# A change to a kernel

A Trainium2 kernel in raw Bass. Each change is traced through the code before it is run; then its result is given, and at the end why.

## The inputs

From the reference program:

~~~python
kernel_name = 'mk_gnn_ffn_d2_gnn_r8_62f190'
~~~

The reference program's inputs, by name, type and shape:

~~~text
x: float32 [6250, 256]
src: int32 [100000]
dst: int32 [100000]
edge_attr_256: float32 [100000, 256]
L0_gnn_W_f: float32 [256, 128]
L0_gnn_a_src_f: float32 [4, 32]
L0_gnn_a_dst_f: float32 [4, 32]
L0_gnn_b_f: float32 [128]
L0_gnn_W_b: float32 [256, 128]
L0_gnn_a_src_b: float32 [4, 32]
L0_gnn_a_dst_b: float32 [4, 32]
L0_gnn_b_b: float32 [128]
L0_gnn_W_fuse: float32 [256, 256]
L0_gnn_b_fuse: float32 [256]
L0_gnn_gamma: float32 [256]
L0_gnn_beta: float32 [256]
L0_gnn_run_mean: float32 [256]
L0_gnn_run_var: float32 [256]
L0_ffn_Wg: float32 [256, 8]
L0_ffn_bg: float32 [8]
L0_ffn_W1: float32 [8, 256, 512]
L0_ffn_b1: float32 [8, 512]
L0_ffn_W2: float32 [8, 512, 256]
L0_ffn_b2: float32 [8, 256]
L1_gnn_Wq: float32 [256, 256]
L1_gnn_bq: float32 [256]
L1_gnn_Wk: float32 [256, 256]
L1_gnn_bk: float32 [256]
L1_gnn_Wv: float32 [256, 256]
L1_gnn_bv: float32 [256]
L1_gnn_We: float32 [256, 256]
L1_gnn_Ws: float32 [256, 256]
L1_gnn_bs: float32 [256]
L1_ffn_W_fx: float32 [256, 512]
L1_ffn_b_fx: float32 [512]
L1_ffn_W_x: float32 [256, 512]
L1_ffn_b_x: float32 [512]
L1_ffn_W_slice: float32 [64, 64]
L1_ffn_b_slice: float32 [64]
L1_ffn_W_q: float32 [64, 64]
L1_ffn_W_k: float32 [64, 64]
L1_ffn_W_v: float32 [64, 64]
L1_ffn_W_out: float32 [512, 256]
L1_ffn_b_out: float32 [256]
L1_ffn_temperature: float32 [1, 8, 1, 1]
~~~

## The kernel

This version passes the check below. Parts that the changes do not touch are left out, as marked.

~~~python
import concourse.bass as bass
from concourse import mybir
from contextlib import ExitStack
FP32 = mybir.dt.float32
BF16 = mybir.dt.bfloat16
I32 = mybir.dt.int32
ALU = mybir.AluOpType
ACT = mybir.ActivationFunctionType
AX = mybir.AxisListType
P = 128
N, D = 6250, 256
E = 100000
NI = -(-N // P)
NG, GT = 7, 7
assert NG * GT == NI
B = 8
T = 784
EP = P * T
NBLK = T // B
LO = 64
# ... lines 21 to 24 left out
TW = 136
BIG = 1.0e30
LN_EPS = BN_EPS = 1e-5
EXP = 8
HID = 512
PARTS = (2, 3, 2)
# ... lines 31 to 35 left out
class Chip:
    def semaphores(self, phase, prefix):
        made = []
        def semaphore(name):
            made.append(self.nc.alloc_semaphore(prefix + name))
            return made[-1]
        def clear():
            self.nc.clear_and_free_semaphores(made)
            self.nc.all_engine_barrier()
        phase.callback(clear)
        return semaphore
# ... lines 47 to 63 left out
def over_groups(eng, prepare, step):
    prepare(0, 0)
    with eng.Fori(0, NG // 2) as i:
# ... lines 67 to 72 stand in the diff
    return [(p0, 112), (112, p1)]
def one_hots(c, oh, ol, t0, k):
    nc = c.nc
    digit = lambda q, n: c.dig[:, k, q, bass.ds(t0, B)].unsqueeze(1).to_broadcast([P, n, B])
    nc.vector.tensor_tensor(oh, c.places[:], digit(0, P), ALU.is_equal)
    return nc.vector.tensor_tensor(ol, c.places[:, 0:LO, :], digit(1, LO), ALU.is_equal)
def ends_of_segments(c, v, hist, offs, tmp, junk, base, ends):
    tt, ts = c.nc.vector.tensor_tensor, c.nc.vector.tensor_scalar
# ... lines 81 to 96 left out
def count_targets(c):
    nc, A = c.nc, c.A
    U = 2
    key, rec = c.key, c.rec
    with ExitStack() as s:
        sb = lambda n, shape, dt=FP32: s.enter_context(nc.sbuf_tensor(n, shape, dt))
# ... lines 103 to 106 left out
        with ExitStack() as s1:
            sb1 = lambda n, shape, dt=FP32: s1.enter_context(nc.sbuf_tensor(n, shape, dt))
            sem = c.semaphores(s1, "h_")
            pb = lambda n: s1.enter_context(nc.psum_tensor(n, [P, 512], FP32))
# ... lines 111 to 114 left out
            junk, tot, offs = sb1("h_junk", [P, P]), sb1("h_tot", [P, 1]), sb1("h_offs", [P, 1])
            zeros = c.ar[:].rearrange("p t h -> p (t h)")
# ... lines 117 to 123 left out
            xln = sb1("t_xln", [P, GT, D])
# ... lines 125 to 129 left out
            kz, kld, made, used, hd, hc, off, bd, rz, wr, ids, rd, rw, vs = (sem(n) for n in (
# ... lines 131 to 142 left out
            def _(sp):
# ... lines 144 to 153 left out
                for p0, p1 in slices_of(0, P - 1):
                    sp.dma_start(c.x[p0:p1, :], x[p0 * NI:p1 * NI, :].rearrange("(p i) d -> p (i d)", i=NI)).then_inc(x_in, 16)
# ... lines 156 to 164 left out
                for a in c.st:
                    sp.dma_start(a[0:EP, :].rearrange("(p t) w -> p (t w)", p=P), zeros).then_inc(rz, 16)
                sp.wait_ge(rd, 1)
                sp.dma_start(c.rec_d.rearrange("(p t) w -> p t w", p=P), rec[:]).then_inc(rw, 16)
# ... lines 169 to 183 left out
            def _(v):
# ... lines 185 to 204 left out
                def count(n):
# ... lines 206 to 232 left out
            def _(act):
# ... lines 234 to 244 left out
                def turned(g):
# ... lines 246 to 263 left out
            def _(pe):
                pe.wait_ge(const_made, 1)
                nc.tensor.matmul(psH[:, 0:LO], c.zrow[:, 0:P], c.zrow[:, 0:LO], start=True, stop=False)
                def count(n):
# ... lines 268 to 351 left out
        def rank_pass(k, rec_out):
            with ExitStack() as s2:
                sb2 = lambda n, shape, dt=FP32: s2.enter_context(nc.sbuf_tensor(f"s{k}_{n}", shape, dt))
                sem = c.semaphores(s2, f"s{k}_")
                pb = lambda n, shape=(P, 512), dt=FP32: s2.enter_context(nc.psum_tensor(f"s{k}_{n}", list(shape), dt))
# ... lines 357 to 362 left out
                rank = sb2("rank", [P, 3, B])
# ... lines 364 to 376 left out
                def _(sp):
                    with when(sp):
                        sp.sem_inc(rows_free, U)
                        with sp.Fori(0, NBLK // U) as i:
                            for u in range(U):
                                sp.wait_ge(sct[u], (i + 1) * (16 * B))
                                sp.sem_inc(rows_free, 1)
# ... lines 384 to 429 left out
                def _(act):
                    with when(act):
                        with act.Fori(0, NBLK // U) as i:
                            for u in range(U):
                                blk = i * U + u
                                act.wait_ge(tp, blk + 1)
                                nc.scalar.activation(oht[:, u, :, :].rearrange("p j n -> p (j n)"), psT[u][:, :],
                                                     ACT.Copy).then_inc(tpc, 1)
                                for j in range(B // 2):
                                    act.wait_ge(hu, (blk + U) * (B // 2) + j)
                                    nc.scalar.activation(tab[:, j, :], psH[:, 0:LO], ACT.Copy).then_inc(tbc, 1)
# ... lines 441 to 473 left out
                def _(pool):
                    with when(pool):
                        with pool.Fori(0, NBLK // U) as i:
                            for u in range(U):
                                pool.wait_ge(pd, i * U + u + 1)
                                c.alone(pool)
                                for j in range(B):
                                    pool.indirect_dma_start(rec_out, bass.IndirectOffsetOnAxis(ap=pos[:, u, j:j + 1], axis=0),
                                                            row[:, u, j, :], None).then_inc(sct[u], 16)
                        for u in range(U):
                            pool.wait_ge(sct[u], 16 * B * (NBLK // U))
        rank_pass(0, c.rec_d)
def exchange(c, v, src, dst, k, j):
    tt = c.nc.vector.tensor_tensor
# ... lines 488 to 496 left out
        last = tt(large, lo, hi, ALU.max)
    elif j == 1 or groups == 1 or blocks == 2:
        split = lambda a: a.rearrange("p (m d g) j -> p m d g j", d=2, g=groups)
        whole = dst[:]
        turned = lambda at, step: bass.AP(whole.tensor, at, [whole.ap[0]] + [
# ... lines 502 to 504 left out
        last = tt(turned(j, n - j), trim(lo), trim(hi), ALU.max)
# ... lines 506 to 514 left out
        last = exchange(c, v, cur, other, k, 1 << e)
        cur, other = other, cur
    return cur, other, last
def target_logits(c):
    nc = c.nc
    tab = c.t1
    with ExitStack() as s:
        sb = lambda n, shape, dt=FP32: s.enter_context(nc.sbuf_tensor(f"a0_{n}", shape, dt))
        sem = c.semaphores(s, "a0_")
        val = sb("val", [P, T, 4])
        first = sb("first", [P, TW])
        rl, fg, vl = (sem(n) for n in ("rl", "fg", "vl"))
        block = s.enter_context(nc.Block())
        keys = c.rec[:, :, 0]
        @block.sync
        def _(sp):
            sp.dma_start(c.rec[:], c.rec_d.rearrange("(p t) w -> p t w", p=P)).then_inc(rl, 16)
            sp.dma_start(val[:], c.st[0][0:EP, :].rearrange("(p t) w -> p t w", p=P)).then_inc(vl, 16)
            sp.wait_ge(vl, 16)
        @block.gpsimd
        def _(pool):
            pool.wait_ge(rl, 16)
            c.alone(pool)
            pool.indirect_dma_start(first[:], None, tab, bass.IndirectOffsetOnAxis(ap=c.rec[:, 0, 0:1], axis=0)).then_inc(fg, 16)
            pool.wait_ge(fg, 16)
# ... lines 540 to 554 left out
def graph_passes(c):
# ... lines 556 to 561 left out
    with ExitStack() as s:
        sb = lambda n, shape, dt=FP32: s.enter_context(nc.sbuf_tensor(f"g_{n}", shape, dt))
        sem = c.semaphores(s, "g_")
# ... lines 565 to 576 left out
        spare = [s.enter_context(nc.psum_tensor(f"g_spare{n}", [P, 512], FP32)) for n in range(2)]
        oh, ol = sb("oh", [P, U, P, B], BF16), sb("ol", [P, U, LO, B], BF16)
        hist, tmp, base = sb("hist", [P, LO]), sb("tmp", [P, LO]), sb("base", [P, LO])
        junk, tot, offs, ends = sb("junk", [P, P]), sb("tot", [P, 1]), sb("offs", [P, 1]), sb("ends", [P, 2, LO], I32)
# ... lines 581 to 592 left out
        block = s.enter_context(nc.Block())
# ... lines 594 to 868 left out
def order_attributes(c):
    nc, A = c.nc, c.A
    U = 2
    with ExitStack() as s:
        sb = lambda n, shape, dt=FP32: s.enter_context(nc.sbuf_tensor("o_" + n, shape, dt))
        sem = c.semaphores(s, "o_")
        idx, rows = sb("idx", [P, U, B, 4], I32), sb("rows", [P, U, B, D])
        staged, so0, so1, g0, g1, free = (sem(n) for n in ("staged", "so0", "so1", "g0", "g1", "free"))
        so, got = [so0, so1], [g0, g1]
        block = s.enter_context(nc.Block())
        @block.gpsimd
        def _(pool):
            with pool.If(c.flag_on(pool) > 0):
                with pool.Fori(0, NBLK // U) as i:
                    for u in range(U):
                        pool.wait_ge(free, i * U + u + 1)
                        c.alone(pool)
                        nc.gpsimd.tensor_copy(idx[:, u], c.rec[:, bass.ds((i * U + u) * B, B), :]).then_inc(staged, 1)
                        pool.wait_ge(staged, i * U + u + 1)
                        c.alone(pool)
                        for j in range(B):
                            pool.indirect_dma_start(rows[:, u, j, :], None, A["edge_attr_256"],
                                                    bass.IndirectOffsetOnAxis(ap=idx[:, u, j, 2:3], axis=0)).then_inc(got[u], 16)
        @block.sync
        def _(sp):
            with sp.If(c.flag_on(sp) > 0):
                sp.sem_inc(free, U)
                with sp.Fori(0, NBLK // U) as i:
                    for u in range(U):
                        sp.wait_ge(got[u], (i + 1) * (16 * B))
                        sp.dma_start(c.ea_sorted.rearrange("(p t) w -> p (t w)", p=P)[:, bass.ds((i * U + u) * (B * D), B * D)],
                                     rows[:, u, :, :]).then_inc(so[u], 16)
                        sp.wait_ge(so[u], (i + 1) * 16)
                        sp.sem_inc(free, 1)
def edge_pass(c):
# ... lines 904 to 907 left out
    with ExitStack() as s:
        sb = lambda n, shape, dt=FP32: s.enter_context(nc.sbuf_tensor(f"e1_{n}", shape, dt))
        sem = c.semaphores(s, "e1_")
        pb = lambda n: s.enter_context(nc.psum_tensor(f"e1_{n}", [P, 512], FP32))
# ... lines 912 to 919 left out
        wv, before = sb("wv", [P, B, D]), sb("before", [P, D])
        st = sb("st", [P, U, B, SW])
        ld, gq0, gq1, eg0, eg1, used, exd, cwd, dnd, std, so0, so1, free, dump, tp, tcp, ep, ed = (
            sem(n) for n in ("ld", "gq0", "gq1", "eg0", "eg1", "used", "exd", "cwd", "dnd", "std", "so0",
                             "so1", "free", "dump", "tp", "tcp", "ep", "ed"))
# ... lines 925 to 928 left out
        block = s.enter_context(nc.Block())
        nrows = B // 2 * 16
        @block.sync
        def _(sp):
# ... lines 933 to 938 left out
            def load_attributes(b, u):
                at_ = bass.ds(b * (B * D), B * D)
                rows = lambda a: a.rearrange("(p t) w -> p (t w)", t=T)[:, at_]
# ... lines 942 to 1115 left out
def join_tails(c, layer, other_loads=None):
# ... lines 1117 to 1120 left out
    with ExitStack() as s:
        sb = lambda n, shape, dt=FP32: s.enter_context(nc.sbuf_tensor(f"j{layer}_{n}", shape, dt))
        sem = c.semaphores(s, f"j{layer}_")
        pb = lambda n: s.enter_context(nc.psum_tensor(f"j{layer}_{n}", [P, 512], FP32))
        nxt = sb("nxt", [P, nd], I32)
        last, opened, key, first, before = (sb(n, [P, nd]) for n in ("last", "open", "key", "first", "before"))
        same, pen = sb("same", [P, nd, P]), sb("pen", [P, nd, P])
# ... lines 1128 to 1130 left out
        none, nth, kidx, rowof, rowto = sb("none", [P, nd]), sb("nth", [P, 1]), sb("kidx", [P, nd], I32), sb("rowof", [P, nd], I32), sb("rowto", [P, nd], I32)
# ... lines 1132 to 1140 left out
        keyed, found, fetched, counted, weighed, powers, joined, stored = (sem(n) for n in (
            "keyed", "found", "fetched", "counted", "weighed", "powers", "joined", "stored"))
        block = s.enter_context(nc.Block())
        @block.sync
        def _(sp):
            sp.wait_ge(nz, 1)
            firsts = (c.rec_d.rearrange("(p t) w -> p t w", t=T)[:, 0, 0:1], c.first_s)
            for d in range(nd):
                with nc.allow_non_contiguous_dma("one word of each partition's first record"):
                    sp.dma_start(nxt[0:P - 1, d:d + 1], firsts[d][1:P, :]).then_inc(nl, 16)
            if other_loads is not None:
                other_loads(sp)
            sp.wait_ge(nl, 16 * nd)
# ... lines 1154 to 1245 left out
        def _(act):
            act.wait_ge(xd, 1)
            nc.scalar.activation(fac[:], fac[:], ACT.Exp).then_inc(fd, 1)
            act.wait_ge(weighed, 1)
            nc.scalar.activation(both[:].rearrange("p n d h -> p (n d h)"), both[:].rearrange("p n d h -> p (n d h)"),
                                 ACT.Exp).then_inc(powers, 1)
# ... lines 1252 to 1265 left out
def combine_directions(c):
    nc, A = c.nc, c.A
    HH, ROW = 4, P + 8
    with ExitStack() as s:
        sb = lambda n, shape, dt=FP32: s.enter_context(nc.sbuf_tensor(f"c0_{n}", shape, dt))
        sem = c.semaphores(s, "c0_")
        pb = lambda n: s.enter_context(nc.psum_tensor(f"c0_{n}", [P, 512], FP32))
        endn = sb("endn", [P, 2, NI], I32)
        rows, own = sb("rows", [P, 2, 2, GT, ROW]), sb("own", [P, 2, 2, GT, TW])
# ... lines 1275 to 1282 left out
        ends_in, ld, var_in, var_out, ready, shift, shifted = (sem(n) for n in (
# ... lines 1284 to 1286 left out
        block = s.enter_context(nc.Block())
# ... lines 1288 to 1309 left out
        def _(pool):
            pool.wait_ge(ends_in, 32)
            for g in range(NG):
                if g >= 2:
                    pool.wait_ge(used, g - 1)
                c.alone(pool)
                for d in range(2):
                    for j in range(GT):
                        pool.indirect_dma_start(rows[:, g % 2, d, j, :], None, c.state0[d][0:EP + 1, :],
                                                bass.IndirectOffsetOnAxis(ap=endn[:, d, g * GT + j:g * GT + j + 1], axis=0)
                                                ).then_inc(got[g % 2], 16)
# ... lines 1321 to 1379 left out
            def step(g, par, ahead):
                if ahead:
                    weigh(g + 1, 1 - par)
                fuse(g)
# ... lines 1384 to 1393 left out
            def step(g, par, ahead):
                if ahead:
                    exps(g + 1, 1 - par)
                for j in range(GT):
                    act.wait_ge(tr, g * GT + j + 1)
                    nc.scalar.activation(cT[:, :, j * P:(j + 1) * P],
                                         psT[j % 2][:, 0:2 * P].rearrange("p (k n) -> p k n", k=2), ACT.Copy).then_inc(tc, 1)
# ... lines 1401 to 1428 left out
def normalize_group(c, v, w, xln, g, vin, root, xr):
    layernorm_stats(c, v, w, lambda j: c.x[:, bass.ds((g * GT + j) * D, D)], GT, vin, root, g + 1)
    for j in range(GT):
        c.nc.vector.tensor_scalar(xln[:, j, 0:D], c.x[:, bass.ds((g * GT + j) * D, D)], w["mv"][:, j, 0:1],
                                  w["rstd"][:, j:j + 1], ALU.subtract, ALU.mult).then_inc(xr, 1)
# ... lines 1434 to 1448 left out
def experts(c):
# ... lines 1450 to 1452 left out
    with ExitStack() as s:
        sb = lambda n, shape, dt=FP32: s.enter_context(nc.sbuf_tensor("m_" + n, shape, dt))
        sem = c.semaphores(s, "m_")
        pb = lambda n: s.enter_context(nc.psum_tensor("m_" + n, [P, 512], FP32))
# ... lines 1457 to 1461 left out
        xln = part(0, 2 * GT * D).rearrange("p (u j d) -> p u j d", u=2, j=GT)
# ... lines 1463 to 1471 left out
        gate, rank = sb("gate", [P, GT, EXP]), sb("rank", [P, GT, EXP])
        gt, eq = sb("gt", [P, GT, EXP, EXP]), sb("eq", [P, GT, EXP, EXP])
        lower = sb("lower", [P, EXP, EXP])
        mask = [sb(f"mask{n}", [P, EXP, k * GT]) for n, k in enumerate(PARTS)]
        pref = [sb(f"pref{n}", [P, EXP, k * GT]) for n, k in enumerate(PARTS)]
        again = [sb(f"again{n}", [P, EXP, k * GT]) for n, k in enumerate(PARTS)]
        val = sb("val", [P, EXP, max(PARTS) * GT])
        top, both = sb("top", [P, max(PARTS) * GT]), sb("both", [P, max(PARTS) * GT])
        cnt, tilef, begin, base = (sb(n, [P, EXP]) for n in ("cnt", "tilef", "begin", "base"))
        tilei = sb("tilei", [P, EXP], I32)
        count_up = sb("count_up", [P, NT])
# ... lines 1483 to 1489 stand in the diff
        xtd, xtc, hd, hb, gl, htd, htc, yd, yb, fu = (sem(n) for n in (
            "xtd", "xtc", "hd", "hb", "gl", "htd", "htc", "yd", "yb", "fu"))
        sc, fg = [sem(f"sc{r}") for r in range(4)], [sem(f"fg{r}") for r in range(4)]
        lx, st = [sem(f"lx{r}") for r in range(R3)], [sem(f"st{r}") for r in range(R3)]
        block = s.enter_context(nc.Block())
        col = lambda i: c.x[:, i * D:(i + 1) * D]
        first_col = [sum(PARTS[:n]) * GT for n in range(len(PARTS) + 1)]
        part_of_tile = lambda t: max(n for n in range(len(PARTS)) if TILES[n] <= t)
        at_slot = lambda i, k: bass.IndirectOffsetOnAxis(ap=slot[:, i, k:k + 1], axis=0)
# ... lines 1499 to 1502 left out
        def _(sp):
            sp.dma_start(wg[:], A["L0_ffn_Wg"].rearrange("(k p) n -> p k n", p=P)).then_inc(ld, 16)
            sp.dma_start(bg[:], row_bcast(A["L0_ffn_bg"], 0, EXP)).then_inc(ld, 16)
# ... lines 1506 to 1512 left out
            def load(t):
                n = part_of_tile(t)
                if t == TILES[n]:
                    for r in range(4):
                        sp.wait_ge(sc[r], 32 * of_ring(first_col[n + 1], r, 4))
# ... lines 1518 to 1520 left out
            def store(t):
                sp.wait_ge(yb, t + 1)
                sp.dma_start(tile_rows(c.ys, t), rows_out[:, t % R3, :]).then_inc(st[t % R3], 16)
            sp.wait_ge(ldw, 64 * EXP)
            sp.wait_ge(md, NG)
# ... lines 1526 to 1535 left out
        def _(pool):
# ... lines 1537 to 1541 left out
            for n in range(len(PARTS)):
                nc.gpsimd.memset(again[n][:, :, 0:1], 0.0)
            nc.gpsimd.affine_select(out=lower[:], in_=lower[:], compare_op=ALU.is_gt, fill=0.0, base=0,
                                    pattern=[[1, EXP], [-1, EXP]], channel_multiplier=0).then_inc(lw, 1)
            for i in range(NI):
                pool.wait_ge(rowr, i + 1)
# ... lines 1548 to 1554 stand in the diff
                for i in range(first_col[n], first_col[n + 1]):
                    if i >= 4:
                        pool.wait_ge(fu, i - 3)
                        c.alone(pool)
                    for k in range(2):
                        pool.indirect_dma_start(got[:, i % 4, k, :], None, c.ys[n], at_slot(i, k)).then_inc(fg[i % 4], 16)
        @block.vector
        def _(v):
            tt, ts, copy = nc.vector.tensor_tensor, nc.vector.tensor_scalar, nc.vector.tensor_copy
            def normalize(g):
# ... lines 1565 to 1577 left out
                for j in js:
                    ts(xln[:, g % 2, j - g * GT, :], col(j), mv[:, j, 0:1], rstd[:, j:j + 1],
                       ALU.subtract, ALU.mult).then_inc(xr, 1)
            def choose(g):
# ... lines 1582 to 1598 left out
                ts(mask[n][:, :, o:o + GT].rearrange("p e i -> p i e"), rank[:], 1.5, None, ALU.is_lt).then_inc(md, 1)
            def slots(n):
# ... lines 1601 to 1639 left out
            def place(i):
                if i >= 4:
                    v.wait_ge(sc[i % 4], 32 * (i // 4))
                ts(placed[:, i % 4, :], col(i), mv[:, i, 0:1], rstd[:, i:i + 1], ALU.subtract, ALU.mult).then_inc(rowr, 1)
            def finish(i):
                v.wait_ge(fg[i % 4], 32 * (i // 4 + 1))
                tt(col(i), got[:, i % 4, 0, :], col(i), ALU.add)
                v.drain()
                tt(col(i), got[:, i % 4, 1, :], col(i), ALU.add).then_inc(fu, 1)
            v.wait_ge(lw, 1)
            v.wait_ge(ld, 32)
# ... lines 1651 to 1673 left out
            v.wait_ge(ready, len(PARTS))
            turned_rows(0)
            for t in range(NT + 2):
# ... lines 1677 to 1690 left out
                if t < NI - first_col[1]:
                    place(first_col[1] + t)
                for n in range(len(PARTS) - 1):
# ... lines 1694 to 1701 stand in the diff
            for g in range(NG):
                act.wait_ge(vin, g + 1)
                nc.scalar.activation(rstd[:, g * GT:(g + 1) * GT], rstd[:, g * GT:(g + 1) * GT], ACT.Sqrt).then_inc(root, 1)
# ... lines 1705 to 1721 left out
        def _(pe):
            mm, turn = nc.tensor.matmul, nc.tensor.transpose
            pe.wait_ge(ld, 32)
            def count(n):
                pe.wait_ge(cd, n + 1)
                mm(psHT[0][:, 0:EXP], c.triT[:], cnt[:], start=True, stop=True)
                mm(psHT[0][:, EXP:2 * EXP], c.one[:, 0:1].to_broadcast([P, P]), cnt[:], start=True, stop=True).then_inc(off, 1)
# ... lines 1729 to 1756 left out
            pe.wait_ge(ready, len(PARTS))
            expert = {}
            turn_rows(0)
            for t in range(NT + 2):
# ... lines 1761 to 1778 left out
                if t >= 2:
# ... lines 1780 to 1783 left out
                    for k in range(HC):
                        last = mm(psY[y % 2][:, 0:D], hT[:, y % 2, k, :], w2[:, bass.ds(expert[y] * (HC * D) + k * D, D)],
                                  start=(k == 0), stop=(k == HC - 1))
# ... lines 1787 to 1792 stand in the diff
        pb = lambda n: s.enter_context(nc.psum_tensor("q_" + n, [P, 512], FP32))
        wall, ball = sb("w", [P, 2, 4 * D]), sb("b", [P, 4 * D])
        w = {"stats": sb("st", [P, GT, 6]), "mv": sb("mv", [P, GT, 2]), "rstd": sb("rs", [P, GT])}
        xln, xT = sb("xln", [P, GT, D]), sb("xT", [P, 2, 2, GT * P])
        start, slots = sb("start", [P, NI], I32), sb("slots", [P, 3, NI], I32)
        some, rank, zeros, ids = (sb(n, [P, NI]) for n in ("some", "rank", "zeros", "ids"))
        tot, offs = sb("tot", [P, 1]), sb("offs", [P, 2])
        psN = pb("psN")
        qrow, kvrow, srow = sb("qrow", [P, 2, GT, D]), sb("kvrow", [P, 2, GT, 2 * D]), sb("srow", [P, GT, D])
        twice = sb("twice", [P, 2, GT, 2, D])
        psT = [pb("psT0"), pb("psT1")]
        psO = [[pb(f"psO{r}{n}") for n in range(2)] for r in range(2)]
        ld, vin, root, xr, tr, tc, mm, od, rows, st0, st1 = (sem(n) for n in (
            "ld", "vin", "root", "xr", "tr", "tc", "mm", "od", "rows", "st0", "st1"))
        starts_in, counted, summed, slots_made, numbered, twice_free, sc0, sc1, ends_in, turned = (sem(n) for n in (
            "starts_in", "counted", "summed", "slots_made", "numbered", "twice_free", "sc0", "sc1", "ends_in", "turned"))
# ... lines 1809 to 1814 stand in the diff
            for n, (wn, bn) in enumerate((("Wq", "bq"), ("Wk", "bk"), ("Wv", "bv"), ("Ws", "bs"))):
# ... lines 1816 to 1821 stand in the diff
            sp.sem_inc(st1, 16)
            def step(g, par, ahead):
                sp.wait_ge(rows, g + 1)
                sp.dma_start(c.kv.rearrange("(p i) w -> p (i w)", i=NI)[:, bass.ds(g * (2 * GT * D), 2 * GT * D)],
                             kvrow[:, par]).then_inc(st[par], 16)
            over_groups(sp, lambda g, par: None, step)
# ... lines 1828 to 1837 stand in the diff
            pool.wait_ge(slots_made, 1)
            for g in range(NG):
                for j in range(GT):
# ... lines 1841 to 1843 left out
                    pool.indirect_dma_start(pairs, at_slot(0, i), twice[:, g % 2, j, :, :].rearrange("p r d -> p (r d)"),
                                            None).then_inc(sc[g % 2], 16)
                    for n in range(1, 3):
                        pool.indirect_dma_start(c.q, at_slot(n, i), twice[:, g % 2, j, 0, :], None).then_inc(sc[g % 2], 16)
                if g:
                    pool.wait_ge(sc[1 - g % 2], 3 * GT * 16 * ((g - 1) // 2 + 1))
                    pool.sem_inc(twice_free, 1)
            pool.wait_ge(sc[(NG - 1) % 2], 3 * GT * 16 * ((NG - 1) // 2 + 1))
# ... lines 1852 to 1890 stand in the diff
                    prepare(g + 1, 1 - par)
                v.wait_ge(st[par], turns(g, par, 16))
                v.wait_ge(q_free, g + 1)
                for j in range(GT):
                    v.wait_ge(mm, g * GT + j + 1)
                    o = psO[j % 2]
                    tt(qrow[:, par, j, :], o[0][:, 0:D], ball[:, 0:D], ALU.add).then_inc(q_biased, 1)
# ... lines 1898 to 1909 stand in the diff
                act.wait_ge(vin, g + 1)
                nc.scalar.activation(w["rstd"][:], w["rstd"][:], ACT.Sqrt).then_inc(root, 1)
# ... lines 1912 to 1915 left out
            def prepare(g, par):
                root_of(g)
                for j in range(GT):
                    turned_rows(g, par, j)
            def step(g, par, ahead):
# ... lines 1921 to 1926 stand in the diff
                    act.wait_ge(q_biased, g * GT + j + 1)
                    last = nc.scalar.activation(twice[:, par, j, :, :], qrow[:, par, j, :].unsqueeze(1).to_broadcast([P, 2, D]),
                                                ACT.Copy, scale=float(C) ** -0.5)
                    last.then_inc(q_copied, 1)
# ... lines 1931 to 1943 stand in the diff
                    pe.wait_ge(tc, g * GT + j - 1)
                for k in range(2):
                    last = nc.tensor.transpose(psT[j % 2][:, k * P:(k + 1) * P], xln[:, j, k * P:(k + 1) * P], c.ident[:])
                last.then_inc(tr, 1)
# ... lines 1948 to 1953 stand in the diff
                    pe.wait_ge(od, g * GT + j + (1 if j else 2))
                    for n in range(2):
                        for k in range(2):
                            last = nc.tensor.matmul(psO[j % 2][n][:, :], xT[:, par, k, j * P:(j + 1) * P],
                                                    wall[:, k, n * 512:(n + 1) * 512], start=(k == 0), stop=(k == 1))
                    last.then_inc(mm, 1)
                    if ahead and j:
                        turn(g + 1, j - 1)
                if ahead:
# ... lines 1963 to 2012 stand in the diff
    nc, A = c.nc, c.A
    ones = D
    XW = D + 1
    with ExitStack() as s:
        sb = lambda n, shape, dt=FP32: s.enter_context(nc.sbuf_tensor("f_" + n, shape, dt))
        sem = c.semaphores(s, "f_")
# ... lines 2019 to 2026 left out
        ld = sem("ld")
        def loads(sp):
            f = "L1_ffn_"
            sp.dma_start(wx[:], A[f + "W_x"].rearrange("(k p) n -> p k n", p=P)).then_inc(ld, 16)
            sp.dma_start(wfx[:], A[f + "W_fx"].rearrange("(k p) n -> p k n", p=P)).then_inc(ld, 16)
            sp.dma_start(wsl[:], A[f + "W_slice"]).then_inc(ld, 16)
            for n, name in enumerate(("W_q", "W_k", "W_v")):
                sp.dma_start(wqkv[:, n, :], A[f + name]).then_inc(ld, 16)
            sp.dma_start(wout[:], A[f + "W_out"].rearrange("(h c) n -> c h n", c=SC)).then_inc(ld, 16)
            with nc.allow_non_contiguous_dma("biases one word per partition"):
                sp.dma_start(bx[:], A[f + "b_x"].rearrange("(h c) -> c h", c=SC)).then_inc(ld, 16)
            sp.dma_start(bsl[:], row_bcast(A[f + "b_slice"], 0, SG)).then_inc(ld, 16)
            sp.dma_start(bfx[:], A[f + "b_fx"].rearrange("(a n) -> a n", a=1).to_broadcast([SG, 512])).then_inc(ld, 16)
            sp.dma_start(bout[:], row_bcast(A[f + "b_out"], 0, D)).then_inc(ld, 16)
            sp.dma_start(temp[:], A[f + "temperature"].rearrange("a h b c -> a (h b c)").to_broadcast([P, SH])).then_inc(ld, 16)
            sp.dma_start(endn[:], c.ends[0][1][0:NI * P].rearrange("(p i) -> p i", i=NI)).then_inc(ld, 16)
        join_tails(c, 1, loads)
        with ExitStack() as s1:
# ... lines 2045 to 2050 left out
            def _(sp):
                sp.wait_ge(ld, 208)
            @block.tensor
            def _(pe):
                pe.wait_ge(ld, 208)
# ... lines 2056 to 2068 left out
            def _(act):
                act.wait_ge(t1, 1)
                for q in range(4):
                    last = nc.scalar.activation(wxT[:, 2 * q:2 * q + 2, :, :].rearrange("p a b c -> p (a b c)"),
                                                psA[q][0:SC, :], ACT.Copy)
                last.then_inc(t1c, 1)
            @block.vector
            def _(v):
                tt, ts = nc.vector.tensor_tensor, nc.vector.tensor_scalar
                v.wait_ge(ld, 208)
# ... lines 2079 to 2092 left out
        xln, xT = sb("xln", [P, 2, GT, XW]), sb("xT", [P, 2, GT * P])
        real = sb("real", [P, NI])
        sums = sb("sums", [P, SQ, XW])
        with ExitStack() as s2:
            sb2 = lambda n, shape, dt=FP32: s2.enter_context(nc.sbuf_tensor("f2_" + n, shape, dt))
# ... lines 2098 to 2105 left out
            ri, one, vin, root, xr, tr, tc, lg, lgd, ex, exd, wd, wr, wrc, acc, st, sd = (sem("2" + n) for n in (
# ... lines 2107 to 2113 left out
            def _(sp):
                sp.sem_inc(st[0], 16)
                sp.sem_inc(st[1], 16)
                def step(g, par, ahead):
                    sp.wait_ge(wrc, (g + 1) * GT)
                    sp.dma_start(c.wT[:, bass.ds(g * (SQ * GT * P), SQ * GT * P)], wtT[:, par]).then_inc(st[par], 16)
                over_groups(sp, lambda g, par: None, step)
                sp.wait_ge(st[0], 16 * (NG // 2 + 2))
                sp.wait_ge(st[1], 16 * (NG // 2 + 1))
            @block.gpsimd
            def _(pool):
                nc.gpsimd.iota(real[:], [[1, NI]], base=0, channel_multiplier=NI,
                               allow_small_or_imprecise_dtypes=True).then_inc(ri, 1)
                for g in range(NG):
                    if g >= 2:
                        pool.wait_ge(sent_used, g - 1)
                    c.alone(pool)
                    for j in range(GT):
                        pool.indirect_dma_start(sent[:, g % 2, j, :], None, c.state1[0:EP + 1, :], bass.IndirectOffsetOnAxis(
                            ap=endn[:, g * GT + j:g * GT + j + 1], axis=0)).then_inc(sent_in[g % 2], 16)
            @block.vector
            def _(v):
# ... lines 2136 to 2163 left out
                def prepare(g, par):
                    receive(g, par)
                    normalize_group(c, v, w, xln[:, par], g, vin, root, xr)
                    logits(g, par)
# ... lines 2168 to 2188 left out
            def _(act):
# ... lines 2190 to 2192 left out
                def prepare(g, par):
                    root_and_copies(c, act, w, g, vin, root, tr, tc, psT, xT)
                    exps(g, par)
                def step(g, par, ahead):
                    if ahead:
                        root_and_copies(c, act, w, g + 1, vin, root, tr, tc, psT, xT)
                    act.wait_ge(st[par], turns(g, par, 16))
                    for j in range(GT):
                        act.wait_ge(wr, g * GT + j + 1)
                        nc.scalar.activation(wtT[:, par, :, j * P:(j + 1) * P],
                                             psT[j % 2][:, :].rearrange("p (q n) -> p q n", q=SQ), ACT.Copy).then_inc(wrc, 1)
                    if ahead:
                        exps(g + 1, 1 - par)
                over_groups(act, prepare, step)
            @block.tensor
            def _(pe):
# ... lines 2209 to 2214 left out
                def prepare(g, par):
                    transposes(c, pe, xln[:, par], g, xr, tr, tc, psT)
                    for j in range(GT):
                        pe.wait_ge(tc, g * GT + j + 1)
                        pe.wait_ge(lgd, g * GT + j + (1 if j else 2))
                        for k in range(2):
                            last = mm(psL[j % 2][:, :], xT[:, k, j * P:(j + 1) * P], wc[:, k, :], start=(k == 0), stop=(k == 1))
                        last.then_inc(lg, 1)
# ... lines 2223 to 2245 left out
        with ExitStack() as s3:
# ... lines 2247 to 2316 left out
            def _(act):
                act.wait_ge(back, 5)
                nc.scalar.activation(f3(at[:]), f3(at[:]), ACT.Exp).then_inc(mv, 1)
            @block.vector
            def _(v):
# ... lines 2322 to 2346 left out
                tt(at[:], h3(ps[7][0:SG, :]), hsc(mx[:]), ALU.subtract).then_inc(back, 1)
# ... lines 2348 to 2362 left out
        with ExitStack() as s4:
# ... lines 2364 to 2367 left out
            def _(sp):
                full = (P - 1) * NI
                rows = c.out[0:full, :].rearrange("(p i) d -> p (i d)", i=NI)
                stores = 0
                for g in range(NG):
                    sp.wait_ge(od, (g + 1) * GT)
                    cols = slice(g * GT * D, (g + 1) * GT * D)
                    for p0, p1 in slices_of(0, P - 1):
                        sp.dma_start(rows[p0:p1, cols], c.x[p0:p1, cols]).then_inc(so, 16)
# ... lines 2377 to 2387 left out
            def _(pe):
                for g in range(NG):
                    pe.wait_ge(lw[g % 2], 16 * (g // 2 + 1))
                    for j in range(GT):
                        t = g * GT + j
                        if g:
                            pe.wait_ge(od, t - GT + 1)
                        for q in range(SQ):
                            last = nc.tensor.matmul(psO[j][:, 0:D], wtT[:, g % 2, q, j * P:(j + 1) * P], ow[:, q, :],
                                                    start=(q == 0), stop=(q == SQ - 1))
                        last.then_inc(mmd, 1)
            @block.vector
            def _(v):
                tt = nc.vector.tensor_tensor
                for g in range(NG):
                    xg = c.x[:, g * GT * D:(g + 1) * GT * D].rearrange("p (i d) -> p i d", d=D)
                    tt(xg, xg, bout[:].unsqueeze(1).to_broadcast([P, GT, D]), ALU.add)
                    v.drain()
                    for j in range(GT):
                        v.wait_ge(mmd, g * GT + j + 1)
                        xj = c.x[:, (g * GT + j) * D:(g * GT + j + 1) * D]
                        tt(xj, psO[j][:, 0:D], xj, ALU.add).then_inc(od, 1)
def build(nc, A, out):
# ... lines 2411 to 2414 left out
    c.rec_d, c.key_s, c.first_s = dram("rec_d", (EP, 4), I32), dram("key_s", (EP,), I32), dram("first_s", (P, 1), I32)
# ... lines 2416 to 2421 left out
    c.xs, c.ys = ([dram(f"{w}{n}", ((TILES[n + 1] - TILES[n]) * P, D)) for n in range(len(PARTS))] for w in ("xs", "ys"))
    c.kv, c.q = dram("kv", (NI * P, 512)), dram("q", (4 * NI * P + 2, D))
    with ExitStack() as s:
        sb = lambda n, shape, dt=FP32: s.enter_context(nc.sbuf_tensor(n, shape, dt))
        c.x = sb("x", [P, NI * D])
        c.ident, c.tri, c.triT, c.cols = (sb(n, [P, P]) for n in ("ident", "tri", "triT", "cols"))
        c.identb, c.colsb = sb("identb", [P, P], BF16), sb("colsb", [P, P], BF16)
        c.zrow, c.one = sb("zrow", [P, 2 * D]), sb("one", [P, 1])
# ... lines 2430 to 2432 left out
        edges = s.enter_context(ExitStack())
        se = lambda n, shape, dt=FP32: edges.enter_context(nc.sbuf_tensor(n, shape, dt))
        c.key, c.dig, c.places = se("key", [P, 2, T], I32), se("dig", [P, 2, 2, T + B], BF16), se("places", [P, P, B], BF16)
        c.nid, c.rec, c.sep, c.ar = se("nid", [P, LO]), se("rec", [P, T, 4], I32), se("sep", [P, T]), se("ar", [P, T, 4])
        c.dst_of, c.src_of = se("dst_of", [P, T], I32), se("src_of", [P, T], I32)
        count_targets(c)
        target_logits(c)
        graph_passes(c)
# ... lines 2441 to 2453 stand in the diff
        slice_attention(c)
_INS = [
    'x', 'src', 'dst', 'edge_attr_256', 'L0_gnn_W_f',
# ... lines 2457 to 2479 left out
~~~

## The check

Each version is built for the chip and then run in the instruction-level simulator with its race detector on. The run must end, and the outputs must be finite and agree with the reference within bounds. A version can fail by a data race, a semaphore race, a deadlock, NaN or inf, wrong values, a read of memory that it has not written, or a refusal by the build. The simulator fills memory that was never written with NaN and refuses most reads of bytes that still belong to an earlier tile.

## Change 1, to the kernel above

~~~diff
--- before.py
+++ after.py
@@ -67,6 +67,10 @@
         for par in range(2):
             step(i * 2 + par, par, True)
     step(NG - 1, 0, False)
+def each_group(prepare, step):
+    prepare(0, 0)
+    for g in range(NG):
+        step(g, g % 2, g + 1 < NG)
 def turns(g, par, k):
     return (g // 2 + 1) * k if isinstance(g, int) else (g - par) * (k // 2) + k
 def slices_of(p0, p1):
@@ -1483,7 +1487,7 @@
         cmp = sb("cmp", [P, NT, EXP])
         which = sb("which", [P, NT])
         table = sb("table", [P, NT], I32)
-        slot = sb("slot", [P, NI, 2], I32)
+        slot = c.slot
         psX, psH, psHT, psY = ([pb(f"ps{n}{k}") for k in range(2)] for n in ("X", "H", "HT", "Y"))
         ld, ldw, lw, vin, root, xr, tr, tc, gd, md, cd, off, ready, rowr = (sem(n) for n in (
             "ld", "ldw", "lw", "vin", "root", "xr", "tr", "tc", "gd", "md", "cd", "off", "ready", "rowr"))
@@ -1548,7 +1552,7 @@
                 c.alone(pool)
                 for k in range(2):
                     pool.indirect_dma_start(c.xs[part_of_col(i)], at_slot(i, k), placed[:, i % 4, :], None).then_inc(sc[i % 4], 16)
-            for n in range(len(PARTS)):
+            for n in range(len(PARTS) - 1):
                 for r in range(R3):
                     pool.wait_ge(st[r], 16 * of_ring(TILES[n + 1], r, R3))
                 c.alone(pool)
@@ -1694,8 +1698,6 @@
                     i = first_col[n] + t - TILES[n + 1] - 6
                     if first_col[n] <= i < first_col[n + 1]:
                         finish(i)
-            for i in range(first_col[-2], NI):
-                finish(i)
             v.drain()
         @block.scalar
         def _(act):
@@ -1787,6 +1789,8 @@
                     last.then_inc(yd, 1)
 def layer1_tables(c):
     nc, A = c.nc, c.A
+    late = sum(PARTS[:-1]) * GT
+    assert NI - late == 2 * GT
     with ExitStack() as s:
         sb = lambda n, shape, dt=FP32: s.enter_context(nc.sbuf_tensor("q_" + n, shape, dt))
         sem = c.semaphores(s, "q_")
@@ -1809,6 +1813,11 @@
         q_biased, q_copied, q_free = sem("q_biased"), sem("q_copied"), sem("q_free")
         sc = [sc0, sc1]
         st = [st0, st1]
+        prev = sb("prev", [P, 1], I32)
+        prev_set, edges_in, opened, opened_sum, late_added = (sem(n) for n in (
+            "prev_set", "edges_in", "opened", "opened_sum", "late_added"))
+        late_in = [sem("late_in0"), sem("late_in1")]
+        picked = [twice[:, 1], kvrow[:, 1].rearrange("p j (r d) -> p j r d", r=2)]
         block = s.enter_context(nc.Block())
         @block.sync
         def _(sp):
@@ -1816,6 +1825,11 @@
                 sp.dma_start(wall[:, :, n * D:(n + 1) * D], A["L1_gnn_" + wn].rearrange("(k p) n -> p k n", p=P)).then_inc(ld, 16)
                 sp.dma_start(ball[:, n * D:(n + 1) * D], row_bcast(A["L1_gnn_" + bn], 0, D)).then_inc(ld, 16)
             sp.dma_start(start[:], c.ends[0][0][0:NI * P].rearrange("(p i) -> p i", i=NI)).then_inc(starts_in, 16)
+            records = c.rec_d.rearrange("(p t) w -> p t w", p=P)
+            sp.dma_start(c.rec[:], records).then_inc(edges_in, 16)
+            sp.wait_ge(prev_set, 1)
+            with nc.allow_non_contiguous_dma("one word of each partition's last record"):
+                sp.dma_start(prev[1:P, :], records[0:P - 1, T - 1, 0:1]).then_inc(edges_in, 16)
             sp.dma_start(c.q[0:1, :], c.zrow[0:1, 0:D]).then_inc(ends_in, 16)
             sp.dma_start(c.q[4 * NI * P + 1:4 * NI * P + 2, :], c.zrow[0:1, 0:D]).then_inc(ends_in, 16)
             sp.sem_inc(st0, 16)
@@ -1828,10 +1842,15 @@
             sp.wait_ge(st0, 16 * (NG // 2 + 2))
             sp.wait_ge(st1, 16 * (NG // 2 + 1))
             sp.wait_ge(ends_in, 32)
+            sp.wait_ge(edges_in, 32)
         @block.gpsimd
         def _(pool):
             nc.gpsimd.iota(ids[:], [[1, NI]], base=0, channel_multiplier=NI,
                            allow_small_or_imprecise_dtypes=True).then_inc(numbered, 1)
+            for n in range(NI - late):
+                for k in range(2):
+                    pool.indirect_dma_start(picked[n // GT][:, n % GT, k, :], None, c.ys[-1], bass.IndirectOffsetOnAxis(
+                        ap=c.slot[:, late + n, k:k + 1], axis=0)).then_inc(late_in[n % 2], 16)
             pairs = c.q.rearrange("(r two) d -> r (two d)", two=2)
             at_slot = lambda n, i: bass.IndirectOffsetOnAxis(ap=slots[:, n, i:i + 1], axis=0)
             pool.sem_inc(twice_free, 2)
@@ -1852,39 +1871,71 @@
         @block.vector
         def _(v):
             tt, ts = nc.vector.tensor_tensor, nc.vector.tensor_scalar
-            nc.vector.memset(zeros[:], 0.0)
-            v.wait_ge(starts_in, 16)
-            ts(some[:], start[:], EP, None, ALU.is_lt)
-            v.drain()
-            nc.vector.tensor_tensor_scan(rank[:], some[:], zeros[:], 0.0, ALU.add, ALU.add)
-            v.drain()
-            nc.vector.tensor_copy(tot[:], rank[:, NI - 1:NI]).then_inc(counted, 1)
-            v.drain()
-            tt(rank[:], rank[:], some[:], ALU.subtract)
-            v.wait_ge(summed, 1)
-            nc.vector.tensor_copy(offs[:], psN[:, 0:2])
-            v.wait_ge(numbered, 1)
-            v.drain()
-            ts(rank[:], rank[:], offs[:, 0:1], None, ALU.add)
-            ts(ids[:], ids[:], offs[:, 1:2], None, ALU.add)
-            v.drain()
-            tt(ids[:], ids[:], rank[:], ALU.subtract)
-            v.drain()
-            tt(rank[:], rank[:], ids[:], ALU.subtract)
-            v.drain()
-            tt(rank[:], rank[:], some[:], ALU.mult)
-            v.drain()
-            tt(rank[:], rank[:], ids[:], ALU.add)
-            v.drain()
-            ts(slots[:, 0, :], rank[:], 2.0, 1.0, ALU.mult, ALU.add)
-            ts(slots[:, 1, :], rank[:], 4.0, 4.0, ALU.mult, ALU.add)
-            ts(slots[:, 2, :], rank[:], 4.0, 1.0, ALU.mult, ALU.add).then_inc(slots_made, 1)
-            v.wait_ge(ld, 128)
-            tt(wall[:, :, 2 * D:3 * D], wall[:, :, 2 * D:3 * D], wall[:, :, D:2 * D], ALU.subtract)
-            tt(ball[:, 2 * D:3 * D], ball[:, 2 * D:3 * D], ball[:, D:2 * D], ALU.subtract).then_inc(turned, 1)
-            v.drain()
+            nc.vector.memset(prev[:], -1).then_inc(prev_set, 1)
+            def rank_rows():
+                nc.vector.memset(zeros[:], 0.0)
+                v.wait_ge(starts_in, 16)
+                ts(some[:], start[:], EP, None, ALU.is_lt)
+                v.drain()
+                nc.vector.tensor_tensor_scan(rank[:], some[:], zeros[:], 0.0, ALU.add, ALU.add)
+                v.drain()
+                nc.vector.tensor_copy(tot[:], rank[:, NI - 1:NI]).then_inc(counted, 1)
+                v.drain()
+                tt(rank[:], rank[:], some[:], ALU.subtract)
+                v.wait_ge(summed, 1)
+                nc.vector.tensor_copy(offs[:], psN[:, 0:2])
+                v.wait_ge(numbered, 1)
+                v.drain()
+                ts(rank[:], rank[:], offs[:, 0:1], None, ALU.add)
+                ts(ids[:], ids[:], offs[:, 1:2], None, ALU.add)
+                v.drain()
+                tt(ids[:], ids[:], rank[:], ALU.subtract)
+                v.drain()
+                tt(rank[:], rank[:], ids[:], ALU.subtract)
+                v.drain()
+                tt(rank[:], rank[:], some[:], ALU.mult)
+                v.drain()
+                tt(rank[:], rank[:], ids[:], ALU.add)
+                v.drain()
+                ts(slots[:, 0, :], rank[:], 2.0, 1.0, ALU.mult, ALU.add)
+                ts(slots[:, 1, :], rank[:], 4.0, 4.0, ALU.mult, ALU.add)
+                ts(slots[:, 2, :], rank[:], 4.0, 1.0, ALU.mult, ALU.add).then_inc(slots_made, 1)
+                v.wait_ge(ld, 128)
+                tt(wall[:, :, 2 * D:3 * D], wall[:, :, 2 * D:3 * D], wall[:, :, D:2 * D], ALU.subtract)
+                tt(ball[:, 2 * D:3 * D], ball[:, 2 * D:3 * D], ball[:, D:2 * D], ALU.subtract).then_inc(turned, 1)
+                v.drain()
+            def add_late(n):
+                v.wait_ge(late_in[n % 2], 32 * (n // 2 + 1))
+                xn, rows_n = c.x[:, (late + n) * D:(late + n + 1) * D], picked[n // GT][:, n % GT]
+                tt(xn, rows_n[:, 0, :], xn, ALU.add)
+                v.drain()
+                tt(xn, rows_n[:, 1, :], xn, ALU.add).then_inc(late_added, 1)
+            def segments_of_edges():
+                v.wait_ge(edges_in, 32)
+                k = c.rec[:, :, 0]
+                spare = srow[:].rearrange("p i d -> p (i d)")
+                opens, none, count = spare[:, 0:T], spare[:, T:2 * T], xln[:].rearrange("p i d -> p (i d)")[:, 0:T]
+                nc.vector.memset(none, 0.0)
+                nc.vector.memset(c.same[:, 0:1], 0.0)
+                tt(c.same[:, 1:T], k[:, 1:T], k[:, 0:T - 1], ALU.is_equal)
+                tt(opens[:, 1:T], k[:, 1:T], k[:, 0:T - 1], ALU.not_equal)
+                tt(opens[:, 0:1], k[:, 0:1], prev[:], ALU.not_equal)
+                v.drain()
+                nc.vector.tensor_tensor_scan(count, opens, none, 0.0, ALU.add, ALU.add)
+                ts(c.sep[:], c.same[:], 1.0, BIG, ALU.subtract, ALU.mult)
+                v.drain()
+                nc.vector.tensor_copy(tot[:], count[:, T - 1:T]).then_inc(opened, 1)
+                v.wait_ge(opened_sum, 1)
+                nc.vector.tensor_copy(offs[:, 0:1], psN[:, 2:3])
+                v.drain()
+                ts(count, count, offs[:, 0:1], 2.0, ALU.add, ALU.mult)
+                v.drain()
+                tt(c.q_of[:], count[:, 0:T:2], c.same[:, 1:T:2], ALU.subtract)
+                v.drain()
             def prepare(g, par):
                 normalize_group(c, v, w, xln, g, vin, root, xr)
+                if g == 0:
+                    rank_rows()
             def step(g, par, ahead):
                 if ahead:
                     v.wait_ge(tr, (g + 1) * GT)
@@ -1898,12 +1949,16 @@
                     tt(kvrow[:, par, j, 0:D], o[0][:, D:2 * D], ball[:, D:2 * D], ALU.add)
                     tt(kvrow[:, par, j, D:2 * D], o[1][:, 0:D], ball[:, 2 * D:3 * D], ALU.add)
                     tt(srow[:, j, :], o[1][:, D:2 * D], ball[:, 3 * D:4 * D], ALU.add).then_inc(od, 1)
+                    if g == 0:
+                        add_late(2 * j)
+                        add_late(2 * j + 1)
                 v.drain()
                 v.sem_inc(rows, 1)
                 xg = c.x[:, bass.ds(g * (GT * D), GT * D)]
                 tt(xg, xg, srow[:].rearrange("p i d -> p (i d)"), ALU.add)
                 v.drain()
-            over_groups(v, prepare, step)
+            each_group(prepare, step)
+            segments_of_edges()
         @block.scalar
         def _(act):
             def root_of(g):
@@ -1921,6 +1976,8 @@
                 if ahead:
                     root_of(g + 1)
                 act.wait_ge(twice_free, g + 1)
+                if g == 1:
+                    act.wait_ge(late_added, NI - late)
                 for j in range(GT):
                     if ahead:
                         turned_rows(g + 1, 1 - par, j)
@@ -1931,13 +1988,9 @@
                 act.wait_ge(q_copied, (g + 1) * GT)
                 act.sem_inc(q_free, 1)
             act.sem_inc(q_free, 2)
-            over_groups(act, prepare, step)
+            each_group(prepare, step)
         @block.tensor
         def _(pe):
-            pe.wait_ge(counted, 1)
-            nc.tensor.matmul(psN[:, 0:1], c.triT[:], tot[:], start=True, stop=True)
-            nc.tensor.matmul(psN[:, 1:2], c.one[:, 0:1].to_broadcast([P, P]), tot[:], start=True, stop=True).then_inc(summed, 1)
-            pe.wait_ge(turned, 1)
             def turn(g, j):
                 pe.wait_ge(xr, g * GT + j + 1)
                 if j >= 2:
@@ -1948,6 +2001,10 @@
             def prepare(g, par):
                 for j in range(GT):
                     turn(g, j)
+                pe.wait_ge(counted, 1)
+                nc.tensor.matmul(psN[:, 0:1], c.triT[:], tot[:], start=True, stop=True)
+                nc.tensor.matmul(psN[:, 1:2], c.one[:, 0:1].to_broadcast([P, P]), tot[:], start=True, stop=True).then_inc(summed, 1)
+                pe.wait_ge(turned, 1)
             def step(g, par, ahead):
                 pe.wait_ge(tc, (g + 1) * GT)
                 for j in range(GT):
@@ -1963,50 +2020,8 @@
                     turn(g + 1, GT - 1)
             pe.sem_inc(od, 2)
             over_groups(pe, prepare, step)
-def reload_edges(c):
-    nc = c.nc
-    with ExitStack() as s:
-        sb = lambda n, shape, dt=FP32: s.enter_context(nc.sbuf_tensor("r_" + n, shape, dt))
-        sem = c.semaphores(s, "r_")
-        opens, zeros, count = (sb(n, [P, T]) for n in ("opens", "zeros", "count"))
-        prev, tot, offs = sb("prev", [P, 1], I32), sb("tot", [P, 1]), sb("offs", [P, 1])
-        psN = s.enter_context(nc.psum_tensor("r_psN", [P, 512], FP32))
-        rl, prev_set, counted, summed = (sem(n) for n in ("ld", "prev_set", "counted", "summed"))
-        block = s.enter_context(nc.Block())
-        @block.sync
-        def _(sp):
-            rows = c.rec_d.rearrange("(p t) w -> p t w", p=P)
-            sp.dma_start(c.rec[:], rows).then_inc(rl, 16)
-            sp.wait_ge(prev_set, 1)
-            with nc.allow_non_contiguous_dma("one word of each partition's last record"):
-                sp.dma_start(prev[1:P, :], rows[0:P - 1, T - 1, 0:1]).then_inc(rl, 16)
-            sp.wait_ge(rl, 32)
-        @block.vector
-        def _(v):
-            nc.vector.memset(prev[:], -1).then_inc(prev_set, 1)
-            nc.vector.memset(zeros[:], 0.0)
-            v.wait_ge(rl, 32)
-            k = c.rec[:, :, 0]
-            nc.vector.memset(c.same[:, 0:1], 0.0)
-            nc.vector.tensor_tensor(c.same[:, 1:T], k[:, 1:T], k[:, 0:T - 1], ALU.is_equal)
-            nc.vector.tensor_tensor(opens[:, 1:T], k[:, 1:T], k[:, 0:T - 1], ALU.not_equal)
-            nc.vector.tensor_tensor(opens[:, 0:1], k[:, 0:1], prev[:], ALU.not_equal)
-            v.drain()
-            nc.vector.tensor_tensor_scan(count[:], opens[:], zeros[:], 0.0, ALU.add, ALU.add)
-            nc.vector.tensor_scalar(c.sep[:], c.same[:], 1.0, BIG, ALU.subtract, ALU.mult)
-            v.drain()
-            nc.vector.tensor_copy(tot[:], count[:, T - 1:T]).then_inc(counted, 1)
-            v.wait_ge(summed, 1)
-            nc.vector.tensor_copy(offs[:], psN[:, 0:1])
-            v.drain()
-            nc.vector.tensor_scalar(count[:], count[:], offs[:, 0:1], 2.0, ALU.add, ALU.mult)
-            v.drain()
-            nc.vector.tensor_tensor(c.q_of[:], count[:, 0:T:2], c.same[:, 1:T:2], ALU.subtract)
-            v.drain()
-        @block.tensor
-        def _(pe):
-            pe.wait_ge(counted, 1)
-            nc.tensor.matmul(psN[:, 0:1], c.triT[:], tot[:], start=True, stop=True).then_inc(summed, 1)
+            pe.wait_ge(opened, 1)
+            nc.tensor.matmul(psN[:, 2:3], c.triT[:], tot[:], start=True, stop=True).then_inc(opened_sum, 1)
 SH, SG, SC = 8, 64, 64
 SQ = SH * SG // P
 def slice_attention(c):
@@ -2441,13 +2456,13 @@
         join_tails(c, 0)
         edges.close()
         combine_directions(c)
+        c.slot = sb("slot", [P, NI, 2], I32)
         experts(c)
-        layer1_tables(c)
         edges = s.enter_context(ExitStack())
         se = lambda n, shape, dt=FP32: edges.enter_context(nc.sbuf_tensor(n, shape, dt))
         c.rec, c.sep, c.same = se("rec1", [P, T, 4], I32), se("sep1", [P, T]), se("same1", [P, T])
         c.q_of = se("q_of", [P, T // 2], I32)
-        reload_edges(c)
+        layer1_tables(c)
         order_attributes(c)
         edge_pass(c)
         edges.close()
~~~

### Trace

1. The diff, hunk by hunk.
 - `each_group`: a Python-unrolled form of `over_groups`.
 - `slot = c.slot`: the experts' index table moves to a longer-lived buffer.
 - Pool in `experts`: loop over parts shortened to n = 0, 1.
 - Vector in `experts`: the last `finish(i)` calls removed.
 - `layer1_tables`: adds `late`, `prev`, semaphores `prev_set, edges_in, opened, opened_sum, late_added, late_in0, late_in1`, and views `picked` on `twice[:, 1]` and `kvrow[:, 1]`.
 - Sync: loads `c.rec` and `prev`, with a final wait on `edges_in`.
 - Pool: 28 gathers from `c.ys[-1]`.
 - Vector: `rank_rows`, `add_late`, `segments_of_edges`, unrolled groups.
 - Scalar: wait on `late_added` at g = 1, unrolled groups.
 - PE: rank matmuls moved into `prepare`, a third one into `psN[:, 2:3]` at the end.
 - `reload_edges` removed. `build` allocates `c.slot` and the edge buffers before `layer1_tables`.

2. `each_group` trips: prepare(0, 0), then (0, 0, True), (1, 1, True), ..., (5, 1, True), (6, 0, False). `over_groups` gives the same list, with pairs 0 to 5 and then `step(NG - 1, 0, False)`. PE and sync still use the register loop. `turns(g, par, 16)` with integer g = 3 is 32; the register form gives (3 - 1) * 8 + 16 = 32. The counts agree.

3. Indices. `late` = (2 + 3) * 7 = 35 and NI - late = 14, so the assert holds. `picked[0]` is [P, 7, 2, 256] and `picked[1]` is [P, 7, 512] split by r = 2 into the same shape. n = 0..6 use the first and 7..13 the second. In `experts`, part 2 covers columns 35..48, exactly the calls removed. `c.ys[-1]` is `c.ys[2]`, which the removed trip n = 2 gathered from. `c.slot` is written by the same experts code under the alias `slot`, and the following phase reads columns 35..48.

4. Are the late sums in time? Columns 35..48 are groups 5 and 6. Group 5 is normalized by `prepare(5)` inside step 4, while all `add_late` calls sit in step 0, j = 0..6, n = 0..13, followed by `v.drain()`. The order holds on Vector. The two adds of one column have a drain between them.

5. Do the borrowed buffers get overwritten early? Vector writes `kvrow[:, 1]` first in step 1, after its own reads. Scalar writes `twice[:, 1]` first at g = 1 behind `act.wait_ge(late_added, NI - late)`, and `late_added` reaches 14 in step 0. Pool's scatter from `twice[:, 0]` touches the other half. This closes.

6. Does the new PE position make a cycle? Vector `prepare(0)` normalizes first, which needs `root`; Scalar gives it from `vin`. PE runs turn(0, 0..6), with `tc` supplied by Scalar's `turned_rows`. Only then does PE wait `counted`, which `rank_rows` raises after normalization. Vector waits `summed`, PE supplies it, then PE waits `turned`, which needs `ld` 128. No cycle. Pool queues the late gathers ahead of `slots_made`, and these need nothing from Vector. No cycle there either.

7. Scratch at the end. `spare` holds 7 * 256 = 1792 words against 2T = 1568, and `xln` holds 1792 against 784. Transposes of group 6 precede the group 6 matmuls on PE, and matmuls complete in program order by the Trainium skill's TensorE page; Vector has waited `mm` 49 before it writes `xln`. `srow` was last read before `v.drain()`. `psN[:, 2:3]` is written after `opened`, long after the read of columns 0:2, and read after `opened_sum`. `tot` is rewritten after `summed`. Sound.

8. `edges_in` has two DMAs, and both its waits ask for 32, the full sum. `prev` is set to -1, `prev_set` gates the load of rows 1..127, so partition 0 stays -1. Sound.

9. Space, in bytes per partition: `wall` 8192, `ball` 4096, `xln` 7168, `xT` 14336, `qrow` 14336, `kvrow` 28672, `srow` 7168, `twice` 28672 make 112640. `c.x` adds 50176, the edge buffers 12544 + 3136 + 3136 + 1568 = 20384, giving 183200. Printed constants and small tiles add under 10 KiB, against about 208 KiB. No tight total shows. PSUM uses 1 + 2 + 4 = 7 banks.

10. The late gathers' semaphores. Pool runs
 `for n in range(NI - late): for k in range(2): pool.indirect_dma_start(...).then_inc(late_in[n % 2], 16)`
with no wait between trips. Vector runs `v.wait_ge(late_in[n % 2], 32 * (n // 2 + 1))`.
 By hand: n = 0 puts 32 on `late_in[0]`, n = 1 puts 32 on `late_in[1]`, n = 2 puts another 32 on `late_in[0]`, and so on to n = 12, total 7 * 32 = 224. For n = 0 Vector waits for 32 of 224. Question: can increments other than n = 0's meet that wait?

11. Is anything holding n = 2 back until n = 0 has been consumed? Pool's loop contains no `wait_ge`; `late_added` is waited on only by Scalar. So up to seven columns share `late_in[0]` in flight. The Trainium skill's DMA page says each of 16 engines posts its own +1, that these engines finish independently, and that two in-flight DMAs on one semaphore let an earlier threshold pass before the earlier DMA has fully landed. With n = 2 already queued, engines that run ahead can supply counts while another engine still owes a share of n = 0. The value 32 does not identify n = 0's two gathers.

12. Could the common Pool queue close this? The same page denies that one queue orders the completion of DMAs, and nothing orders DMAs across the 16 engines. A middle trip, n = 6, waits 128 on `late_in[0]` while n = 8, 10, 12 may add to it: same fault. Only n = 12 and n = 13 wait for the full 224.

13. Contrast with the ring in `experts`: `pool.wait_ge(fu, i - 3)` precedes column i's gathers, and `fg[i % 4]` for i - 4 was consumed by `finish(i - 4)` before `fu` reached i - 3. One column per semaphore is in flight there. The printed waits on `sct[u]` (scatters) and on `got[u]` (gathers) ask for whole blocks, gated by `rows_free` and `free`. The new loop has two semaphores but no such gate.

14. Removed waits: Pool's trip n = 2 waited `st[r]` for all of part 2's stores into `c.ys[2]`. Whether sync waits for them at its end stands in left-out lines, so the ordering of those stores against the new gathers, and against the clear of `st`, stays open. `c.alone(pool)` is absent before the new gathers; its body is left out too.

15. Weighing. Arithmetic, buffer reuse, PE order and space close. The ambiguous waits on `late_in0` and `late_in1` arise on every build of this loop, since no line separates trip n from n + 2. The data consequence, a stale row read, is possible behind it, but the wait itself is what a detector can object to first. The forecast is a semaphore race in `layer1_tables` at `add_late`. The open store drain of step 14 would also fall near this class.

Verdict before the run: it fails with a semaphore race (chance of passing: 17 in 100).

### Result

The version failed with a semaphore race.

~~~text
SemaphoreRace: DVE (I-28038) waits for semaphore $130 q_late_in0 >= 32, which can be met by Pool (I-27305) (incremented it to 16), Pool (I-27308) (incremented it to 32) and also by Pool (I-27377) (incremented it to 208), Pool (I-27380) (incremented it to 224): on hardware the wait may pass after either.
~~~

## Trying a fix

Steps 10 and 11 found this fault. The message's `q_late_in0 >= 32` is `add_late(0)`; 16 and 32 are the two gathers of n = 0, while 208 and 224 are those of n = 12. No wait orders them, so the wait must count all 14 DMAs on its semaphore.

~~~diff
--- before.py
+++ after.py
@@ -1906,5 +1906,5 @@
                 v.drain()
             def add_late(n):
-                v.wait_ge(late_in[n % 2], 32 * (n // 2 + 1))
+                v.wait_ge(late_in[n % 2], 16 * (NI - late))
                 xn, rows_n = c.x[:, (late + n) * D:(late + n + 1) * D], picked[n // GT][:, n % GT]
                 tt(xn, rows_n[:, 0, :], xn, ALU.add)
~~~

Each semaphore receives 7 columns times 2 gathers times 16, which is 224, and 16 * (NI - late) is also 224, so no uncounted increment remains. Pool issues these gathers before any wait on Vector, so the stronger wait closes no cycle. Later columns repeat a wait that has already been met. The remaining risk is step 14: the stores into `c.ys[2]` may not be awaited in the left-out lines of sync, and the new gathers would then expose that. Chance of passing: 84 in 100.

The patched version passed the check.

The run confirms that waiting for the full 224 removes the race; the patched version was not run on a chip. The patch cures the fault, and the late adds stay in step 0. It gives up overlap: `add_late(0)` and `add_late(1)` together wait for all 28 gathers. The cause's "must count all 14 DMAs" is too strong: a gate in Pool's loop or more semaphores would also do. No printed line shows another such wait.

## Why change 1 failed

The rule is in the Trainium skill's DMA page: engines finish independently, so with several DMAs in flight on one semaphore a threshold below the total does not identify a DMA. Before the change, `pool.wait_ge(fu, i - 3)` kept one column in flight on each `fg` semaphore. A chip could be harmed too: `tt(xn, rows_n[:, 0, :], xn, ALU.add)` could add rows that have not fully landed. That page reports such stale reads on trn2.

The trace in hindsight. The forecast was right, and by the real cause. Steps 10 to 12 decided it, and they hold. Step 14 left two doubts resting on left-out lines: the dropped `pool.wait_ge(st[r], ...)` for part 2 and the missing `c.alone(pool)`. The patched version keeps both as they are, so the check does not object to them; that settles nothing about the chip. The space sum of step 9 and the PE order of step 6 are likewise unchanged in the patched version.

To carry over. When a change issues a batch of DMAs ahead on shared semaphores, check whether each wait asks for everything that can be in flight on its semaphore. A per-item threshold below that total needs a gate that holds back the later DMAs until the wait has passed or the DMAs that it counts have landed.
